# A change to a kernel

A Trainium2 kernel in raw Bass. Each change is traced through the code before it is run; then its result is given, and at the end why.

## The inputs

From the reference program:

~~~python
kernel_name = 'mk_decoder_postln_d1_seqx_r4_0f22d7'
~~~

The reference program's inputs, by name, type and shape:

~~~text
x: float32 [4, 512, 512]
ctx_2048: float32 [4, 512, 512]
L0_attn_conv_w: float32 [8192, 1, 4]
L0_attn_w_qkv: float32 [512, 8192]
L0_attn_w_z: float32 [512, 4096]
L0_attn_w_b: float32 [512, 32]
L0_attn_w_a: float32 [512, 32]
L0_attn_w_out: float32 [4096, 512]
L0_attn_dt_bias: float32 [32]
L0_attn_A_log: float32 [32]
L0_attn_norm_w: float32 [128]
L0_xattn_w: float32 [512]
L0_xattn_u: float32 [512]
L0_ffn_A: float32 [64, 16, 512]
L0_ffn_B: float32 [64, 512, 16]
L0_ffn_W: float32 [512, 512]
L0_ffn_bias: float32 [512]
~~~

## The kernel

This version passes the check below. Parts that the changes do not touch are left out, as marked.

~~~python
from contextlib import ExitStack
import numpy as np
import concourse.bass as bass
from concourse import mybir
F32 = mybir.dt.float32
F32R = mybir.dt.float32r
ALU = mybir.AluOpType
ACT = mybir.ActivationFunctionType
AXX = mybir.AxisListType.X
B, S, D = 4, 512, 512
HV, HK, DH = 32, 16, 128
HJ = HV // HK
C = 128
NC = S // C
KT = D // 128
TAPS = 4
NT = B * NC
NA, NR, TOPK = 64, 16, 4
AR = NA * NR
Q = 32
NS = HK * NC
DIAG = 16 * 128 + 16
UNIT = 8 * DIAG
# ... lines 24 to 36 stand in the diff
    yst by_token stats2 rstd2 x2 turned2 x2T
    arrows sq vec n2 m8 i8 idx pick route chosen v zz
    biased zT_in zT base product sum stats3 rstd3 yn""".split()
def decoder_kernel(nc, a, out):
    with ExitStack() as ctx:
        t, names = {}, []
        def sb(scope, name, *shape, dtype=F32):
# ... lines 44 to 49 left out
        dram = lambda name, shape: nc.dram_tensor(name, shape, F32, kind="Internal").ap()
        scratch = {"decay": dram("decay_scratch", (HV, B * S)), "ends": dram("ends_scratch", (HV, NT)),
                   "x_hi": dram("x_hi_scratch", (NC, 128, KT * B * C)), "x_lo": dram("x_lo_scratch", (NC, 128, KT * B * C)),
                   "M": dram("M_scratch", (8 * UNIT + DIAG,)), "T": dram("T_scratch", (8 * 128 * Q + 16 * Q + 16,))}
        banks = [ctx.enter_context(nc.psum_tensor(f"bank{i}", [128, 512], F32)) for i in range(8)]
        sb(ctx, "acc", 128, B, NC, D)
# ... lines 56 to 62 stand in the diff
            for name, size in (("N16", 272), ("T16", 272), ("prods", 512), ("W16", 64)):
                sb(attn, name, 64, size)
            with ExitStack() as prep:
                sb(prep, "wab", 128, KT, 2 * HV)
                sb(prep, "xT", 128, NC, KT, B, C)
                sb(prep, "stack", 2 * HV, B * S)
                for name in ("yrow", "ex", "wr", "lg"):
                    sb(prep, name, HV, B * S)
                for name in ("dt", "negA"):
                    sb(prep, name, HV, 1)
                sb(prep, "ends", HV, NT)
                for name in ("xs_hi", "xs_lo"):
                    sb(prep, name, 128, NC, KT, B, C, dtype=F32R)
# ... lines 76 to 90 stand in the diff
                             ("xn0", D), ("xn1", D), *((f"{n}{i}", S + 1) for n in "opq" for i in range(2)),
                             *((f"{n}{i}", S) for n in ("d1_", "d2_", "d3_", "d4_", "ev") for i in range(2)),
                             ("ffn_A", KT, AR), ("ffn_B", 8, D), ("ffn_W", KT, D), ("bias", D), ("iota", NA),
                             ("y0", D), ("y1", D), ("yst0", KT, C), ("yst1", KT, C),
                             *((f"x2_{i}", D) for i in range(NC)), *((f"x2T{i}", KT, C) for i in range(NC)),
                             ("z0", AR), ("z1", AR), ("zT", 8, C), ("vec0", AR), ("vec1", AR), ("n2", NA), ("m8", 8), ("idx", 8),
                             ("route", NA), ("v", NR), ("sn0", 16), ("sn1", 16), ("sm0", 16), ("sm1", 16)):
            sb(ctx, name, 128, *shape)
        sb(ctx, "i8", 128, 8, dtype=mybir.dt.uint32)
        tail(nc, a, t, banks, out, sems(ctx, TAIL_SEMS))
def setup(nc, a, t, banks, scratch, on):
    stack, yrow, ex, wr, lg, negA = (t[n] for n in ("stack", "yrow", "ex", "wr", "lg", "negA"))
    chunks = lambda r: r[:].rearrange("p (n c) -> p n c", c=C)
    def sync(sp):
# ... lines 105 to 114 left out
        for c in range(NC):
            for n, part in enumerate(("hi", "lo")):
                sp.wait_ge(on["x_split"], 2 * c + n + 1)
                sp.dma_start(scratch[f"x_{part}"][c], t[f"xs_{part}"][:, c].rearrange("p k b t -> p (k b t)").bitcast(F32)).then_inc(on["d_scratch"], 16)
        sp.wait_ge(on["others"], 1)
        sp.dma_start(scratch["decay"], ex[:]).then_inc(on["d_scratch"], 16)
        sp.wait_ge(on["ends"], 1)
        sp.dma_start(scratch["ends"], t["ends"][:]).then_inc(on["d_scratch"], 16)
        sp.wait_ge(on["zeroed"], 1)
        sp.dma_start(scratch["T"][0:8 * 128 * Q].rearrange("(p n) -> p n", p=128), t["U0"][:, 0:2, :].rearrange("p u s -> p (u s)")).then_inc(on["d_scratch"], 16)
        sp.wait_ge(on["d_in"], 64)
        sp.wait_ge(on["d_scratch"], 48 + 32 * NC)
    def gpsimd(pool):
        pool.memset(t["half"][:], 0.5).then_inc(on["ones"], 1)
        for name in ("U0", "U1", "T64", "T16"):
            pool.memset(t[name][:], 0.0).then_inc(on["zeroed"], 1)
        pool.wait_ge(on["zeroed"], 4)
        pool.memset(t["T16"][:].rearrange("p (i e) -> p i e", e=17)[:, :, 0], 1.0).then_inc(on["ones"], 1)
    def tensor(pe):
        pe.wait_ge(on["d_first"], 64)
        for b in range(B):
            for k in range(KT):
                mm = pe.matmul(banks[b][0:64, :], lhsT=t["wab"][:, k, :], rhs=t["xT"][:, :, k, b, :], start=k == 0, stop=k == KT - 1)
            mm.then_inc(on["ab"], 1)
        pe.wait_ge(on["cums"], 1)
        pe.wait_ge(on["betas"], B)
        pe.wait_ge(on["d_in"], 64)
        for n in range(NT):
            mm = pe.transpose(banks[4 + n // 8][:, (n % 8) * 64:(n % 8) * 64 + 64], stack[:, n * C:(n + 1) * C], t["eye4"][0:64, 0, 0:64])
            if n % 8 == 7:
                mm.then_inc(on["tokens"], 1)
    def scalar(act):
        act.wait_ge(on["d_first"], 64)
        for c in range(NC):
            act.activation(t["xs_hi"][:, c], t["xT"][:, c], ACT.Copy).then_inc(on["x_split"], 1)
            act.wait_ge(on["x_split"], 2 * c + 2)
        for b in range(B):
            s = slice(b * S, (b + 1) * S)
            act.wait_ge(on["ab"], b + 1)
            act.wait_ge(on["d_first"], 64)
            act.activation(yrow[:, s], banks[b][0:HV, :], ACT.Identity, bias=t["dt"][:]).then_inc(on["yrow"], 1)
            act.activation(stack[HV:2 * HV, s], banks[b][HV:2 * HV, :], ACT.Sigmoid).then_inc(on["betas"], 1)
        act.wait_ge(on["yrow"], B)
        act.activation(ex[:], yrow[:], ACT.Abs).then_inc(on["exs"], 1)
        act.wait_ge(on["exs"], 1)
        act.activation(ex[:], ex[:], ACT.Exp, scale=-1.0).then_inc(on["exs"], 1)
        act.activation(negA[:], negA[:], ACT.Exp).then_inc(on["exs"], 1)
        act.wait_ge(on["w_plus"], 1)
        act.activation(lg[:], wr[:], ACT.Ln).then_inc(on["ln"], 1)
        act.wait_ge(on["gates"], 9)
        act.activation(ex[:], yrow[:], ACT.Exp, scale=negA[:]).then_inc(on["exs"], 1)
        for h in range(2):
            act.wait_ge(on["tokens"], h + 1)
            act.activation(t["tok"][:, 2 * h:2 * h + 2, :, :].rearrange("p b c n -> p (b c n)"), banks[4 + h][:],
                           ACT.Copy).then_inc(on["tok_copied"], 1)
    def vector(dve):
        tiny = stack[0:HV, :]
        for c in range(NC):
            dve.wait_ge(on["x_split"], 2 * c + 1)
            dve.tensor_tensor(t["xs_lo"][:, c], t["xT"][:, c], t["xs_hi"][:, c], ALU.subtract).then_inc(on["x_split"], 1)
        dve.wait_ge(on["exs"], 2)
        dve.tensor_scalar(wr[:], ex[:], 1.0, None, ALU.add).then_inc(on["w_plus"], 1)
        dve.wait_ge(on["exs"], 3)
        dve.tensor_scalar(negA[:], negA[:], -1.0, None, ALU.mult).then_inc(on["gates"], 1)
        dve.wait_ge(on["ln"], 1)
        dve.tensor_scalar(wr[:], wr[:], -1.0, None, ALU.add).then_inc(on["gates"], 1)
        dve.wait_ge(on["gates"], 2)
        dve.tensor_scalar(tiny, wr[:], 0.0, None, ALU.is_equal).then_inc(on["gates"], 1)
        dve.wait_ge(on["gates"], 3)
        dve.tensor_tensor(wr[:], wr[:], tiny, ALU.add).then_inc(on["gates"], 1)
        dve.wait_ge(on["gates"], 4)
        dve.tensor_tensor(lg[:], lg[:], tiny, ALU.add).then_inc(on["gates"], 1)
        dve.wait_ge(on["gates"], 5)
        dve.reciprocal(wr[:], wr[:]).then_inc(on["gates"], 1)
        dve.wait_ge(on["gates"], 6)
        dve.tensor_tensor(lg[:], lg[:], wr[:], ALU.mult).then_inc(on["gates"], 1)
        dve.wait_ge(on["gates"], 7)
        dve.tensor_tensor(lg[:], lg[:], ex[:], ALU.mult).then_inc(on["gates"], 1)
        dve.wait_ge(on["gates"], 8)
        dve.scalar_tensor_tensor(out=yrow[:], in0=yrow[:], scalar=0.0, in1=lg[:], op0=ALU.max, op1=ALU.add).then_inc(on["gates"], 1)
        dve.memset(wr[:], 0.0).then_inc(on["gates"], 1)
        dve.wait_ge(on["gates"], 10)
        dve.wait_ge(on["exs"], 4)
        dve.tensor_copy(chunks(wr)[:, :, 0:1], chunks(ex)[:, :, 0:1]).then_inc(on["gates"], 1)
        dve.wait_ge(on["gates"], 11)
        dve.memset(chunks(ex)[:, :, 0:1], 0.0).then_inc(on["others"], 1)
        dve.wait_ge(on["others"], 1)
        dve.tensor_tensor_scan(stack[0:HV, :], ex[:], wr[:], 0.0, ALU.mult, ALU.add).then_inc(on["cums"], 1)
        dve.wait_ge(on["cums"], 1)
        dve.tensor_copy(t["ends"][:].rearrange("p (c b) -> p b c", c=NC),
                        stack[0:HV, :].rearrange("p (b c s) -> p b c s", b=B, c=NC)[:, :, :, C - 1]).then_inc(on["ends"], 1)
# ... lines 206 to 211 left out
def attention(nc, a, t, banks, scratch, on):
    decay_rows = scratch["decay"].rearrange("(h j) (b c s) -> c h j b s", j=HJ, b=B, c=NC)
    ends_rows = scratch["ends"].rearrange("(h j) (c b) -> c h j b", j=HJ, b=B)
    tok = t["tok"][:].rearrange("p b c (k h j) -> p b c k h j", k=2, j=HJ)
# ... lines 216 to 218 left out
    lo, hi = slice(0, 64), slice(64, 128)
    below = t["level"][:].unsqueeze(1).broadcast_to([128, 8, Q])
    N16, T16, prods, W16 = (t[n] for n in ("N16", "T16", "prods", "W16"))
    diagonal = lambda x, n: x[:].rearrange("p (b e) -> p b e", e=17 * n)[:, :, 0:16 * n].rearrange("p b (r c) -> p b r c", c=16)
    M_units = scratch["M"][0:8 * UNIT].rearrange("(u x) -> u x", u=8)[:, 0:128 * 128].rearrange("u (s t) -> s u t", s=128)
    M_diagonal = lambda h: scratch["M"][h * DIAG:h * DIAG + 8 * UNIT].rearrange("(b x) -> b x", x=2 * DIAG)[:, 0:16 * 128].rearrange(
        "b (s t) -> b s t", t=128)[:, :, 0:16]
    T_diagonal = lambda h: scratch["T"][h * (16 * Q + 16):h * (16 * Q + 16) + 8 * 128 * Q].rearrange("(b x) -> b x", x=Q * Q)[:, 0:16 * Q].rearrange(
# ... lines 227 to 239 stand in the diff
    def sync(sp):
        def fetch_w(h, k):
# ... lines 242 to 253 stand in the diff
            if 0 <= p < NS and p % NC == 0:
                if p:
                    sp.wait_ge(on["tap"], 12 * p)
                sp.dma_start(t["convw"][:], a["conv_w"][p // NC]).then_inc(on["d_conv"], 16)
            if 0 <= s < NS:
                for half in range(2):
                    sp.wait_ge(on["M"], 2 * s + half + 1)
                    sp.dma_start(M_units[:, 4 * half:4 * half + 4], M8[:, 4 * half:4 * half + 4]).then_inc(on["d_M"], 16)
                sp.wait_ge(on["d_M"], 32 * (s + 1))
                for h in range(2):
# ... lines 264 to 271 stand in the diff
                for h in range(2):
# ... lines 273 to 283 stand in the diff
                    sp.wait_ge(on["z"], 2 * n)
                for part in ("hi", "lo"):
                    sp.dma_start(t[f"x_{part}"][:].rearrange("p k b t -> p (k b t)").bitcast(F32), scratch[f"x_{part}"][n % NC]).then_inc(on["d_x"], 16)
# ... lines 287 to 292 stand in the diff
                if k == 0:
                    if s:
                        pe.wait_ge(on["xf"], s)
                    pe.wait_ge(on["silu"], 4 * s + 2)
                elif s:
                    pe.wait_ge(on["U_done"], s)
                for b in range(B):
                    mm = pe.transpose(solve_bank(k)[:, b * C:(b + 1) * C], two("kq", s)[:, b, k, :], eye)
# ... lines 301 to 310 left out
        def by_token(s):
            for j in range(HJ):
                pe.wait_ge(on["P"], 2 * s + j + 1)
# ... lines 314 to 317 left out
        def x_part(s, n):
# ... lines 319 to 322 left out
            else:
                pe.wait_ge(on["Tc"], s + 1)
# ... lines 325 to 331 left out
            mm.then_inc(on["X"], 1)
        def y_part(s, n):
            y8 = blocks8(solve_bank(1))
            pe.wait_ge(on["Xc"], 2 * s + n + 1)
            pe.wait_ge(on["Uc"], 2 * s + n + 1)
# ... lines 337 to 341 left out
            mm.then_inc(on["Y"], 1)
        def join_a(s):
            x64 = by_unit(solve_bank(0))
            pe.wait_ge(on["T64"], s + 1)
            for u in range(8):
                mm = pe.matmul(x64[hi, u], lhsT=M8[lo, u, hi], rhs=T64[:, u, :], start=True, stop=True)
            mm.then_inc(on["XF"], 1)
        def join_b(s):
            u64, U = by_unit(solve_bank(1)), two("U", s)
            pe.wait_ge(on["xf"], s + 1)
            pe.wait_ge(on["Y4_read"], s + 1)
            for u in range(8):
                mm = pe.matmul(u64[lo, u], lhsT=xf[hi, u, :], rhs=U[hi, u, hi], start=True, stop=True)
            mm.then_inc(on["UF"], 1)
        def read(s):
            if s % NC == 0:
                return
            kq = two("kq", s)
            for half in range(2):
                pe.wait_ge(on["acc"], 4 * (s - 1) + half + 1)
                if half == 0:
# ... lines 363 to 369 stand in the diff
                mm.then_inc(on["KS"], 1)
            for half in range(2):
                pe.wait_ge(on["acc"], 4 * (s - 1) + half + 3)
                for i in range(2):
                    b = 2 * half + i
                    mm = pe.matmul(banks[6 + half][:, i * 256:(i + 1) * 256], lhsT=kq[:, b, 1, :], rhs=St[:, b], start=True, stop=True)
                mm.then_inc(on["QS"], 1)
        def delta(s):
            rhs, U = R if s % NC else two("Vn", s), two("U", s)
            for half in range(2):
                if s % NC:
                    pe.wait_ge(on["R"], 2 * later(s) + half + 1)
                else:
                    if s:
                        pe.wait_ge(on["acc"], 4 * (s - 1) + half + 1)
                    pe.wait_ge(on["Vn"], 2 * s + 2)
                pe.wait_ge(on["U_done"], s + 1)
# ... lines 387 to 389 left out
                mm.then_inc(on["TR"], 1)
        def output(s):
            P = two("P", s)
            for half in range(2):
                if s % NC:
                    pe.wait_ge(on["O_state"], 2 * later(s) + half + 1)
                elif s:
                    pe.wait_ge(on["acc"], 4 * (s - 1) + half + 3)
                pe.wait_ge(on["Dl"], 2 * s + half + 1)
                pe.wait_ge(on["P"], 2 * s + 2)
                for i in range(4):
                    b, j = divmod(4 * half + i, HJ)
# ... lines 402 to 410 stand in the diff
                mm.then_inc(on["SD"], 1)
        def turn(s):
            for j in range(HJ):
                pe.wait_ge(on["og"], 2 * s + j + 1)
                pe.wait_ge(on["on"], s + 1)
                for b in range(B):
                    mm = pe.transpose(banks[6 + j][:, b * C:(b + 1) * C], R[:, b, j], eye)
# ... lines 418 to 431 stand in the diff
                pe.wait_ge(on["y"], 4 * s + j - 1)
            elif s:
                pe.wait_ge(on["z_read"], 2 * (s - 1) + j + 1)
            if j == 0:
                pe.wait_ge(on["d_x"], 32 * (s + 1))
                pe.wait_ge(on["w_lo"], 4 * (s // NC) + 4)
            for i, (k, p, q) in enumerate(TERMS):
# ... lines 439 to 450 left out
        for r in range(-2, NS):
            state, solve, ahead = r >= 0, 0 <= r + 1 < NS, r + 2 < NS
# ... lines 453 to 497 left out
            if state:
                out(r, 3)
    def scalar(act):
        def lengths_kq(s):
            K = two("K", s)
            for k in range(2):
# ... lines 504 to 517 stand in the diff
                act.wait_ge(on["v_turned"], 2 * s + j + 1)
                act.wait_ge(on["nk"], s + 1)
                if s >= 2:
                    act.wait_ge(on["TR"], 2 * (s - 2) + 2)
                for b in range(B):
                    op = act.activation(two("Vn", s)[:, b, j], solve_bank(j)[:, b * C:(b + 1) * C], ACT.Copy, scale=nk(s)[:, b:b + 1])
                op.then_inc(on["Vn"], 1)
        def join_a(s):
            act.wait_ge(on["XF"], s + 1)
            if s:
                act.wait_ge(on["UF"], s)
            act.activation(xf[hi].rearrange("p u s -> p (u s)"), solve_bank(0)[hi, :], ACT.Copy, scale=-1.0).then_inc(on["xf"], 1)
        def join_b(s):
            act.wait_ge(on["UF"], s + 1)
            act.activation(two("U", s)[lo, :, hi], by_unit(solve_bank(1))[lo], ACT.Copy).then_inc(on["U_done"], 1)
        def read(s):
            if s % NC == 0:
                return
            for half in range(2):
                act.wait_ge(on["QS"], 2 * later(s) + half + 1)
                act.wait_ge(on["cum"], s + 1)
                act.wait_ge(on["on"], s)
                for i in range(4):
                    u = 4 * half + i
                    op = act.activation(O[:, u // HJ, u % HJ], banks[6 + half][:, i * C:(i + 1) * C], ACT.Copy, scale=cum(s)[:, u:u + 1])
                op.then_inc(on["O_state"], 1)
        def delta(s):
            for half in range(2):
                act.wait_ge(on["TR"], 2 * s + half + 1)
# ... lines 547 to 553 stand in the diff
                op.then_inc(on["Dl"], 1)
        def update(s):
# ... lines 556 to 569 stand in the diff
                op = act.activation(De[:, u // HJ, u % HJ], O[:, u // HJ, u % HJ], ACT.Square, accum_out=t["ss"][:, u:u + 1])
            op.then_inc(on["ss"], 1)
        def normed(s):
            act.wait_ge(on["ron"], s + 1)
            act.wait_ge(on["TR"], 2 * s + 2)
            if s:
                act.wait_ge(on["on_turned"], 2 * s)
            for u in range(8):
                op = act.activation(R[:, u // HJ, u % HJ], O[:, u // HJ, u % HJ], ACT.Copy, scale=t["ron"][:, u:u + 1])
            op.then_inc(on["on"], 1)
        def turn(s):
            for j in range(HJ):
# ... lines 582 to 588 stand in the diff
            act.wait_ge(on["proj"], 4 * s + j + 1)
            act.wait_ge(on["halo"], 4 * s + j + 1)
            act.activation(xb[:, :, TAPS - 1:], bank[:].rearrange("p (b t) -> p b t", b=B), ACT.Copy).then_inc(on["xb"], 1)
            act.wait_ge(on["d_conv"], 16 * (s // NC + 1))
            if s:
                act.wait_ge(on["silu"], 4 * s + j - 3)
            act.activation(y, bank[:], ACT.Copy, scale=t["convw"][:, j, TAPS - 1:]).then_inc(on["y"], 1)
        def silu(s, j):
            kq, y3 = two("kq", s), t["conv"][:, j].rearrange("p (b t) -> p b t", b=B)
            act.wait_ge(on["tap"], 12 * s + 3 * j + 3)
            if j < 2:
                if s >= 2:
                    act.wait_ge(on["gram"], 2 * (s - 2) + 2)
                    if (s - 2) % NC:
                        act.wait_ge(on["QS"], 2 * (later(s - 2) + 1))
# ... lines 604 to 609 left out
        def gate(s, half):
            act.wait_ge(on["z"], 2 * s + half + 1)
            if s >= 2:
                act.wait_ge(on["og"], 2 * (s - 2) + 2)
            act.activation(two("sz", s)[:, 2 * half:2 * half + 2].rearrange("p b j d -> p (b j d)"), banks[half][:],
                           ACT.Silu).then_inc(on["z_read"], 1)
        def split(s, k):
            if s % NC == 0:
                if s:
                    act.wait_ge(on["z"], 2 * s)
                act.wait_ge(on[f"d_w{k % 2}"], 16 * (2 * (s // NC) + k // 2 + 1))
                act.activation(t["w_hi"][:, k], t["w_raw"][:, k % 2], ACT.Copy).then_inc(on["w_hi"], 1)
        for r in range(-3, NS):
            state, solve, ahead, fresh = r >= 0, 0 <= r + 1 < NS, 0 <= r + 2 < NS, r + 3 < NS
# ... lines 624 to 629 left out
            if state:
                delta(r)
            if solve:
                by_token(r + 1)
            if ahead:
# ... lines 635 to 640 stand in the diff
                lengths(r)
            if ahead:
                project(r + 2, 2)
                silu(r + 2, 1)
                project(r + 2, 3)
# ... lines 646 to 651 stand in the diff
            if state:
                turn(r)
            if ahead:
                gate(r + 2, 1)
            if fresh:
                split(r + 3, 0)
            if solve:
                join_a(r + 1)
            if fresh:
                split(r + 3, 1)
                split(r + 3, 2)
            if solve:
                join_b(r + 1)
            if fresh:
                split(r + 3, 3)
    def vector(dve):
# ... lines 668 to 674 stand in the diff
                dve.tensor_copy(by2(last(s))[:, :, j], t["E"][:, j, :, C - 1]).then_inc(on["last"], 1)
        def read(s):
            if s % NC == 0:
                return
            for half in range(2):
                dve.wait_ge(on["KS"], 2 * later(s) + half + 1)
                dve.wait_ge(on["Vn"], 2 * s + 2)
                dve.wait_ge(on["ncum"], s + 1)
                dve.wait_ge(on["on_turned"], 2 * s)
# ... lines 684 to 687 left out
                op.then_inc(on["R"], 1)
        def gram(s):
            h, c = divmod(s, NC)
            dve.wait_ge(on["squares"], 2 * s + 2)
            if s >= 2:
                dve.wait_ge(on["ron"], s - 1)
                dve.wait_ge(on["Vn"], 2 * (s - 2) + 2)
            dve.tensor_scalar(n2(s), t["sums"][:], EPS_NORM, None, ALU.add).then_inc(on["n2"], 1)
            dve.wait_ge(on["n2"], s + 1)
            dve.reciprocal(r2(s), n2(s)).then_inc(on["r2"], 1)
            dve.tensor_copy(by2(cum(s)), tok[:, :, c, 0, h]).then_inc(on["cum"], 1)
            dve.wait_ge(on["r2"], s + 1)
            dve.tensor_tensor(by2(cf(s)), tok[:, :, c, 1, h], r2(s)[:, 0:4].unsqueeze(2).broadcast_to([128, B, HJ]), ALU.mult).then_inc(on["cf"], 1)
            dve.wait_ge(on["cum"], s + 1)
            dve.tensor_scalar(ncum(s), cum(s), -1.0, None, ALU.mult).then_inc(on["ncum"], 1)
            dve.tensor_scalar(by2(wq(s)), r2(s)[:, 4:8].unsqueeze(2).broadcast_to([128, B, HJ]), 1.0 / DH, None, ALU.mult).then_inc(on["wq"], 1)
            for half in range(2):
                b4 = solve_bank(half)[:].rearrange("p (b k s) -> p b k s", b=2, k=2)
                dve.wait_ge(on["gram"], 2 * s + half + 1)
                if half == 0:
                    dve.wait_ge(on["cf"], s + 1)
                    dve.wait_ge(on["E"], 2 * s + 2)
                    if s:
                        dve.wait_ge(on["XF"], s)
# ... lines 712 to 714 left out
                        op = dve.scalar_tensor_tensor(out=t["M"][:, b, j], in0=b4[:, i, 0], scalar=cf(s)[:, 2 * b + j:2 * b + j + 1],
                                                      in1=t["E"][:, j, b], op0=ALU.mult, op1=ALU.mult)
                op.then_inc(on["M"], 1)
            for half in range(2):
                b4 = solve_bank(half)[:].rearrange("p (b k s) -> p b k s", b=2, k=2)
                if half == 0 and s >= 2:
                    dve.wait_ge(on["PD"], 2 * (s - 2) + 2)
                for j in range(HJ):
                    op = dve.tensor_tensor(two("P", s)[:, 2 * half:2 * half + 2, j], b4[:, :, 1], t["E"][:, j, 2 * half:2 * half + 2], ALU.mult)
                op.then_inc(on["P"], 1)
        def base(s):
            done = lambda n: dve.wait_ge(on["base"], STEPS * s + n)
# ... lines 727 to 729 left out
            dve.tensor_scalar(T2[:, :, 1, 0], N2[:, :, 0, 1], -1.0, None, ALU.mult).then_inc(on["base"], 1)
            dve.tensor_scalar(T4[:, :, 2:4, 1], N4[:, :, 1, 2:4], -1.0, None, ALU.mult).then_inc(on["base"], 1)
            done(1)
            dve.scalar_tensor_tensor(out=pairs(0), in0=N4[:, :, 1, 2:4], scalar=-1.0, in1=T4[:, :, 1, 0].unsqueeze(2).broadcast_to([64, 4, 2]),
                                     op0=ALU.mult, op1=ALU.mult).then_inc(on["base"], 1)
            done(3)
            dve.scalar_tensor_tensor(out=T4[:, :, 2:4, 0], in0=N4[:, :, 0, 2:4], scalar=-1.0, in1=pairs(0),
                                     op0=ALU.mult, op1=ALU.add).then_inc(on["base"], 1)
            done(4)
            dve.tensor_tensor(pairs(1), T4[:, :, 2, 0:2], T4[:, :, 3, 2].unsqueeze(2).broadcast_to([64, 4, 2]), ALU.mult).then_inc(on["base"], 1)
            done(5)
            dve.tensor_tensor(T4[:, :, 3, 0:2], T4[:, :, 3, 0:2], pairs(1), ALU.add).then_inc(on["base"], 1)
            for m, first in ((4, 6), (8, 14)):
# ... lines 743 to 748 left out
                for b in range(count):
                    done(first)
                    dve.tensor_tensor(terms(b), wide(N2m[:, b, up, down].rearrange("p k i -> p i k"), 2),
                                      wide(T2m[:, b, up, up].rearrange("p k j -> p j k"), 1), ALU.mult).then_inc(on["base"], 1)
                for b in range(count):
                    done(first + b + 1)
                    dve.tensor_reduce(W(b), terms(b), AXX, ALU.add, negate=True).then_inc(on["base"], 1)
                for b in range(count):
                    done(first + count + b + 1)
                    dve.tensor_tensor(terms(b), wide(T2m[:, b, down, down], 2), wide(W(b).rearrange("p k j -> p j k"), 1),
                                      ALU.mult).then_inc(on["base"], 1)
                for b in range(count):
                    done(first + 2 * count + b + 1)
                    dve.tensor_reduce(T2m[:, b, down, up], terms(b), AXX, ALU.add).then_inc(on["base"], 1)
        def x_part(s, n):
# ... lines 764 to 766 left out
            else:
                dve.wait_ge(on["Tc"], s + 1)
            dve.transpose(Uc[:], Tc[:]).then_inc(on["Uc"], 1)
            dve.wait_ge(on["X"], 2 * s + n + 1)
# ... lines 771 to 775 left out
            op.then_inc(on["Xc"], 1)
        def y_part(s, n):
            y8, U = blocks8(solve_bank(1)), two("U", s)
            if n == 0:
                dve.wait_ge(on["Y"], 2 * s + 1)
                dve.wait_ge(on["Uc"], 2 * s + 1)
                dve.tensor_tensor(Tc[:], Tc[:], y8, ALU.add).then_inc(on["Tc"], 1)
                return
            dve.wait_ge(on["Tc"], s + 1)
            if s:
                dve.wait_ge(on["XF"], s)
            dve.tensor_copy(T64[0:Q, :, 0:Q], Tc[0:Q])
            dve.tensor_copy(T64[Q:2 * Q, :, Q:2 * Q], Tc[Q:2 * Q])
            dve.wait_ge(on["Y"], 2 * s + 2)
            dve.tensor_copy(T64[Q:2 * Q, :, 0:Q], y8[Q:2 * Q]).then_inc(on["T64"], 1)
            dve.wait_ge(on["Uc"], 2 * s + 2)
            if s >= 2:
                dve.wait_ge(on["TR"], 2 * (s - 2) + 2)
# ... lines 794 to 797 left out
            op.then_inc(on["Y4_read"], 1)
        def output(s):
            for half in range(2):
                o2 = O[:, 2 * half:2 * half + 2].rearrange("p b j d -> p (b j d)")
                z2 = two("sz", s)[:, 2 * half:2 * half + 2].rearrange("p b j d -> p (b j d)")
                bank = banks[6 + half]
                dve.wait_ge(on["PD"], 2 * s + half + 1)
                if s % NC:
                    dve.wait_ge(on["O_state"], 2 * later(s) + half + 1)
                    dve.tensor_tensor(o2, bank[:], o2, ALU.add).then_inc(on["O_sum"], 1)
                    dve.wait_ge(on["O_sum"], 2 * later(s) + half + 1)
                    dve.wait_ge(on["z_read"], 2 * s + 2)
                    dve.tensor_tensor(o2, o2, z2, ALU.mult).then_inc(on["og"], 1)
                else:
                    dve.wait_ge(on["z_read"], 2 * s + 2)
                    if s:
# ... lines 814 to 823 stand in the diff
                    b, j = divmod(4 * half + i, HJ)
                    op = dve.scalar_tensor_tensor(out=St[:, b, j], in0=St[:, b, j], scalar=two("ends", s)[:, j, b:b + 1],
                                                  in1=banks[4 + half][:, i * C:(i + 1) * C], op0=ALU.mult, op1=ALU.add)
                op.then_inc(on["S_next"], 1)
        def factors(s):
            f = t["f"]
            dve.wait_ge(on["ss"], s + 1)
            dve.wait_ge(on["wq"], s + 1)
            if s:
                dve.wait_ge(on["ron"], s)
            dve.tensor_tensor(f[:], t["ss"][:], wq(s), ALU.mult).then_inc(on["f"], 1)
            dve.wait_ge(on["f"], 4 * s + 1)
            dve.tensor_scalar(f[:], f[:], 1.0 / DH, EPS_NORM, ALU.mult, ALU.add).then_inc(on["f"], 1)
            dve.wait_ge(on["f"], 4 * s + 2)
            dve.reciprocal(f[:], f[:]).then_inc(on["f"], 1)
            dve.wait_ge(on["f"], 4 * s + 3)
            dve.tensor_tensor(f[:], f[:], wq(s), ALU.mult).then_inc(on["f"], 1)
# ... lines 841 to 846 stand in the diff
                n = 12 * s + 3 * j + i
                if i == 0:
                    dve.wait_ge(on["y"], 4 * s + j + 1)
                else:
                    dve.wait_ge(on["tap"], n)
                dve.scalar_tensor_tensor(out=y3, in0=xb[:, :, i:i + C], scalar=t["convw"][:, j, i:i + 1], in1=y3,
                                         op0=ALU.mult, op1=ALU.add).then_inc(on["tap"], 1)
        def split(s, k):
            if s % NC == 0:
                dve.wait_ge(on["w_hi"], 4 * (s // NC) + k + 1)
                dve.tensor_tensor(t["w_lo"][:, k], t["w_raw"][:, k % 2], t["w_hi"][:, k], ALU.subtract).then_inc(on["w_lo"], 1)
        for r in range(-3, NS):
            state, solve, ahead, fresh = r >= 0, 0 <= r + 1 < NS, 0 <= r + 2 < NS, r + 3 < NS
# ... lines 860 to 877 left out
                taps(r + 2, 2)
                taps(r + 2, 3)
            if solve:
                x_part(r + 1, 0)
            if fresh:
# ... lines 883 to 888 stand in the diff
                out(r, 0)
            if fresh:
                split(r + 3, 1)
            if state:
                out(r, 1)
            if fresh:
                split(r + 3, 2)
# ... lines 896 to 898 left out
            if fresh:
                split(r + 3, 3)
    def gpsimd(pool):
        def gram(s):
            pool.wait_ge(on["n2"], s + 1)
            if s >= 2:
# ... lines 905 to 910 stand in the diff
                if s:
                    pool.wait_ge(on["ss"], s)
                for i in range(4):
# ... lines 914 to 919 stand in the diff
                pool.wait_ge(on["on"], s)
            pool.tensor_tensor(t["ron"][:], t["f"][:], t["half"][:], ALU.pow).then_inc(on["ron"], 1)
        def project(s, j):
            xb, halo, n = t["xb"][:, j], t["halo"][:, j], 4 * s + j
            if s:
                pool.wait_ge(on["tap"], 3 * (n - 4) + 3)
                pool.wait_ge(on["save"], n - 3)
            if s % NC == 0:
                pool.memset(xb[:, :, 0:TAPS - 1], 0.0).then_inc(on["halo"], 1)
            else:
                pool.tensor_copy(xb[:, :, 0:TAPS - 1], halo).then_inc(on["halo"], 1)
            pool.wait_ge(on["xb"], n + 1)
            pool.wait_ge(on["halo"], n + 1)
            pool.tensor_copy(halo, xb[:, :, C:C + TAPS - 1]).then_inc(on["save"], 1)
        for r in range(-2, NS):
            state, solve, ahead = r >= 0, 0 <= r + 1 < NS, r + 2 < NS
# ... lines 936 to 938 left out
                project(r + 2, 0)
            if state:
                delta(r)
            if ahead:
                project(r + 2, 1)
# ... lines 944 to 950 stand in the diff
        block.scalar(scalar)
        block.vector(vector)
        block.tensor(tensor)
def tail(nc, a, t, banks, out, on):
# ... lines 955 to 966 left out
    def sync(sp):
        def fetch(i):
            if i >= KT:
                sp.wait_ge(on["Ev"], i - KT + 1)
            sp.dma_start(t["ctx"][:, i % KT, :], ctxT[:, i % KT, i // KT, :]).then_inc(on[f"d_ctx{i % KT}"], 16)
# ... lines 972 to 988 left out
    def tensor(pe):
        def norm1(i):
            bank = banks[i % NC]
# ... lines 992 to 1027 left out
        def base(i):
# ... lines 1029 to 1056 left out
    def scalar(act):
# ... lines 1058 to 1067 left out
        def sums(i):
# ... lines 1069 to 1112 left out
    def vector(dve):
# ... lines 1114 to 1144 left out
        def sums(i):
# ... lines 1146 to 1259 left out
    def gpsimd(pool):
# ... lines 1261 to 1274 left out
        def sums(i):
# ... lines 1276 to 1338 left out
def kernel(x, ctx_2048, L0_attn_conv_w, L0_attn_w_qkv, L0_attn_w_z, L0_attn_w_b, L0_attn_w_a, L0_attn_w_out,
# ... lines 1340 to 1353 left out
    row, col = np.arange(128)[:, None] % Q, np.arange(Q)[None, :]
    level = np.stack([-((row // (2 * m) == col // (2 * m)) & (row % (2 * m) >= m) & (col % (2 * m) < m)).astype(np.float32)
# ... lines 1356 to 1377 left out
~~~

## The check

Each version is built for the chip and then run in the instruction-level simulator with its race detector on. The run must end, and the outputs must be finite and agree with the reference within bounds. A version can fail by a data race, a semaphore race, a deadlock, NaN or inf, wrong values, a read of memory that it has not written, or a refusal by the build. The simulator fills memory that was never written with NaN and refuses most reads of bytes that still belong to an earlier tile.

## Change 1, to the kernel above

~~~diff
--- before.py
+++ after.py
@@ -24,13 +24,15 @@
 STEPS = 18
 EPS_NORM, EPS_LN = 1e-6, 1e-5
 OLD = -1e38
-TERMS = [(k, a, b) for k in range(KT) for a, b in (("hi", "hi"), ("hi", "lo"), ("lo", "hi"))]
-SETUP_SEMS = "d_first d_in d_scratch x_split ones zeroed cleared ab yrow exs w_plus ln gates cums others ends betas tokens tok_copied".split()
+PAIRS = (("hi", "hi"), ("hi", "lo"), ("lo", "hi"))
+TERMS = [(k, a, b) for k in range(KT) for a, b in PAIRS]
+OUT_TERMS = [(j, a, b) for j in range(HJ) for a, b in PAIRS]
+SETUP_SEMS = "d_first d_in d_scratch x_split ones zeroed ab yrow exs w_plus ln gates cums others ends betas tokens tok_copied".split()
 ATTENTION_SEMS = """d_x d_w0 d_w1 d_conv d_decay d_ends d_wout d_M d_N d_T d_Tc
     w_hi w_lo proj halo xb y save tap silu z z_read
     E last kq_turned K_read squares n2 r2 nk cum cf ncum wq gram M P v_turned Vn
-    base Tc Uc X Xc Y T64 U_diag Y4_read XF xf UF U_done
-    KS R QS O_state TR Dl De PD O_sum og SD S_first S_next ss f ron on on_turned onT out_proj acc""".split()
+    base Tc Uc X Xc Y T64 Y4_read XF xf UF U_done
+    KS R QS O_state TR Dl De PD O_sum og SD S_first S_next ss f ron on on_turned onT_hi onT_lo wout_hi wout_lo out_proj acc""".split()
 TAIL_SEMS = """d_wkv d_ffn d_ctx0 d_ctx1 d_ctx2 d_ctx3 d_out0 d_out1 fills
     stats1 rstd1 xn1 turned1 x1T
     o d1 A2 d2 E2 m d3 A d4 E ev q p Ap Ev num Aq den rden y yk
@@ -56,7 +58,7 @@
         sb(ctx, "eye4", 128, 4, 128)
         sb(ctx, "half", 128, 8)
         with ExitStack() as attn:
-            for name, *shape in (("level", Q), ("tok", B, NC, 2 * HV), ("normw", 1), ("convw", 4, TAPS), ("wout", HJ, D),
+            for name, *shape in (("level", Q), ("tok", B, NC, 2 * HV), ("normw", 1), ("convw", 4, TAPS), ("wout_raw", D),
                                  ("U0", 8, 128), ("U1", 8, 128)):
                 sb(attn, name, 128, *shape)
             sb(attn, "T64", 64, 8, 64)
@@ -76,15 +78,16 @@
                 setup(nc, a, t, banks, scratch, sems(prep, SETUP_SEMS))
             for name, *shape in (("kq0", B, 2, C), ("kq1", B, 2, C), ("vT", HJ, B, C), ("sz0", B, HJ, DH), ("sz1", B, HJ, DH),
                                  ("xb", 4, B, C + TAPS - 1), ("conv", 4, B * C), ("halo", 4, B, TAPS - 1),
-                                 ("w_raw", 2, 6, 128), ("decay", HJ, B, C), ("E", HJ, B, C),
-                                 ("M", B, HJ, C), ("P0", B, HJ, C), ("P1", B, HJ, C), ("sums", 8), ("junk", 8, C), ("small0", 64),
+                                 ("w_raw", 2, 6, 128), ("E", HJ, B, C),
+                                 ("M", B, HJ, C), ("P0", B, HJ, C), ("P1", B, HJ, C), ("sums", 8), ("small0", 64),
                                  ("small1", 64), ("K0", B, DH), ("K1", B, DH), ("Vn0", B, HJ, DH), ("Vn1", B, HJ, DH),
                                  ("ends0", HJ, B), ("ends1", HJ, B),
                                  ("Tc", 8, Q), ("Uc", 8, Q), ("Xc", 8, Q), ("xf", 8, 64), ("S", B, HJ, DH), ("R", B, HJ, DH),
-                                 ("Dl", B, HJ, DH), ("De", B, HJ, DH), ("O", B, HJ, DH), ("onT", HJ, B, C),
+                                 ("Dl", B, HJ, DH), ("De", B, HJ, DH), ("O", B, HJ, DH),
                                  ("ss", 8), ("f", 8), ("ron", 8)):
                 sb(attn, name, 128, *shape)
-            for name, *shape in (("x_hi", KT, B, C), ("x_lo", KT, B, C), ("w_hi", KT, 6, 128), ("w_lo", KT, 6, 128)):
+            for name, *shape in (("x_hi", KT, B, C), ("x_lo", KT, B, C), ("w_hi", KT, 6, 128), ("w_lo", KT, 6, 128),
+                                 ("wout_hi", HJ, D), ("wout_lo", HJ, D), ("onT_hi", HJ, B, C), ("onT_lo", HJ, B, C)):
                 sb(attn, name, 128, *shape, dtype=F32R)
             attention(nc, a, t, banks, scratch, sems(attn, ATTENTION_SEMS))
         for name, *shape in (("x1T", KT, B, S), ("ctx", KT, S), ("wkv_w", KT), ("wkv_u", KT), ("mhalf", 8), ("stats0", 16), ("stats1", 16),
@@ -227,13 +230,16 @@
         "b (t s) -> b t s", s=Q)[:, :, 0:16]
     T_blocks = scratch["T"][0:8 * 128 * Q].rearrange("(u p s) -> p u s", u=8, s=Q)
     M8 = t["M"][:].rearrange("p b j s -> p (b j) s")
-    Tc, Uc, Xc, T64, xf, St, R, Dl, De, O, onT = (t[n] for n in ("Tc", "Uc", "Xc", "T64", "xf", "S", "R", "Dl", "De", "O", "onT"))
+    Tc, Uc, Xc, T64, xf, St, R, Dl, De, O = (t[n] for n in ("Tc", "Uc", "Xc", "T64", "xf", "S", "R", "Dl", "De", "O"))
     small = lambda s: t[f"small{s % 2}"]
     of = lambda s, n, w=8: small(s)[:, n:n + w]
     n2, r2, nk = (lambda s: of(s, 0)), (lambda s: of(s, 8)), (lambda s: of(s, 16, 4))
     cf, cum, ncum, wq, last = (lambda s: of(s, 24)), (lambda s: of(s, 32)), (lambda s: of(s, 40)), (lambda s: of(s, 48)), (lambda s: of(s, 56))
     two = lambda name, s: t[f"{name}{s % 2}"]
     later = lambda s: 3 * (s // NC) + s % NC - 1
+    grows = lambda s: s % NC < NC - 1
+    grown = lambda s: 3 * (s // NC) + min(s % NC, 3)
+    scaled = lambda s: 2 * (s // NC) + min(max(s % NC - 1, 0), 2)
     solve_bank = lambda n: banks[2 + n % 2]
     blocks8 = lambda bank: bank[:, 0:256].rearrange("p (u s) -> p u s", u=8)
     by_unit = lambda bank: bank[:].rearrange("p (u s) -> p u s", u=8)
@@ -242,12 +248,14 @@
             if 4 * h + k >= 2:
                 sp.wait_ge(on["w_lo"], 4 * h + k - 1)
             sp.dma_start(t["w_raw"][:, k % 2], a["w_proj"][h, :, k]).then_inc(on[f"d_w{k % 2}"], 16)
+        def fetch_wout(h, j):
+            if h + j:
+                sp.wait_ge(on["wout_lo"], HJ * h + j)
+            sp.dma_start(t["wout_raw"][:], a["w_out"][h, :, j]).then_inc(on["d_wout"], 16)
         for r in range(-3, NS):
             s, p, n, i = r + 1, r + 2, r + 3, r
             if 0 <= i and i % NC == 0:
-                if i:
-                    sp.wait_ge(on["out_proj"], 4 * i)
-                sp.dma_start(t["wout"][:], a["w_out"][i // NC]).then_inc(on["d_wout"], 16)
+                fetch_wout(i // NC, 0)
             if n < NS and n % NC == 0:
                 fetch_w(n // NC, 0)
                 fetch_w(n // NC, 1)
@@ -264,8 +272,8 @@
                     sp.dma_start(N16[32 * h:32 * h + 32, 0:256].rearrange("p (s t) -> p s t", t=16), M_diagonal(h)).then_inc(on["d_N"], 16)
             if 0 <= p < NS:
                 if p:
-                    sp.wait_ge(on["E"], 2 * p)
-                sp.dma_start(t["decay"][:].rearrange("p j b s -> p j (b s)"),
+                    sp.wait_ge(on["P"], 2 * p)
+                sp.dma_start(t["E"][:].rearrange("p j b s -> p j (b s)"),
                              decay_rows[p % NC, p // NC].partition_broadcast(128)).then_inc(on["d_decay"], 16)
             if 0 <= s < NS:
                 sp.wait_ge(on["base"], STEPS * (s + 1))
@@ -273,11 +281,13 @@
                     sp.dma_start(T_diagonal(h), T16[32 * h:32 * h + 32, 0:256].rearrange("p (t s) -> p t s", s=16)).then_inc(on["d_T"], 16)
                 sp.wait_ge(on["d_T"], 32 * (s + 1))
                 sp.dma_start(Tc[:], T_blocks).then_inc(on["d_Tc"], 16)
+            if 0 <= i and i % NC == 0:
+                fetch_wout(i // NC, 1)
             if 0 <= p < NS:
                 if p >= 2:
                     sp.wait_ge(on["S_first"], 2 * ((p - 2) // NC + 1))
-                    if later(p - 2) + 1 > 0:
-                        sp.wait_ge(on["S_next"], 2 * (later(p - 2) + 1))
+                    if scaled(p - 1):
+                        sp.wait_ge(on["S_next"], 2 * scaled(p - 1))
                 sp.dma_start(two("ends", p)[:], ends_rows[p % NC, p // NC].partition_broadcast(128)).then_inc(on["d_ends"], 16)
             if n < NS:
                 if n:
@@ -287,6 +297,7 @@
             if n < NS and n % NC == 0:
                 fetch_w(n // NC, 2)
                 fetch_w(n // NC, 3)
+        sp.wait_ge(on["d_ends"], 16 * NS)
     def tensor(pe):
         def turn_kq(s):
             for k in range(2):
@@ -363,7 +374,7 @@
                     pe.wait_ge(on["silu"], 4 * s + 2)
                     pe.wait_ge(on["S_first"], 2 * (s // NC + 1))
                     if s % NC > 1:
-                        pe.wait_ge(on["S_next"], 2 * (later(s - 1) + 1))
+                        pe.wait_ge(on["S_next"], 2 * scaled(s))
                 for i in range(2):
                     b = 2 * half + i
                     mm = pe.matmul(banks[4 + half][:, i * 256:(i + 1) * 256], lhsT=kq[:, b, 0, :], rhs=St[:, b], start=True, stop=True)
@@ -402,9 +413,11 @@
                     mm = pe.matmul(banks[6 + half][:, i * C:(i + 1) * C], lhsT=P[:, b, j], rhs=Dl[:, b, j], start=True, stop=True)
                 mm.then_inc(on["PD"], 1)
         def update(s):
+            if not grows(s):
+                return
             for half in range(2):
-                pe.wait_ge(on["De"], 2 * s + half + 1)
-                pe.wait_ge(on["K_read"], s + 1)
+                pe.wait_ge(on["De"], 2 * grown(s) + half + 1)
+                pe.wait_ge(on["K_read"], grown(s) + 1)
                 for i in range(2):
                     b = 2 * half + i
                     mm = pe.matmul(banks[4 + half][:, i * 256:(i + 1) * 256], lhsT=two("K", s)[:, b], rhs=De[:, b], start=True, stop=True)
@@ -418,14 +431,17 @@
                 mm.then_inc(on["on_turned"], 1)
         def out(s, b):
             if b < 2:
-                if s % NC:
-                    pe.wait_ge(on["S_next"], 2 * later(s) + b + 1)
+                if s % NC == 0:
+                    pe.wait_ge(on["S_first"], 2 * (s // NC) + b + 1)
+                elif grows(s):
+                    pe.wait_ge(on["S_next"], 2 * scaled(s) + b + 1)
                 else:
-                    pe.wait_ge(on["S_first"], 2 * (s // NC) + b + 1)
-            pe.wait_ge(on["onT"], 2 * s + 2)
-            pe.wait_ge(on["d_wout"], 16 * (s // NC + 1))
-            for j in range(HJ):
-                mm = pe.matmul(banks[4 + b][:], lhsT=onT[:, j, b, :], rhs=t["wout"][:, j, :], start=j == 0, stop=j == 1)
+                    pe.wait_ge(on["Dl"], 2 * s + b + 1)
+            pe.wait_ge(on["onT_lo"], 2 * s + 2)
+            pe.wait_ge(on["wout_lo"], HJ * (s // NC + 1))
+            for i, (j, p, q) in enumerate(OUT_TERMS):
+                mm = pe.matmul(banks[4 + b][:], lhsT=t[f"onT_{p}"][:, j, b, :], rhs=t[f"wout_{q}"][:, j, :], start=i == 0,
+                               stop=i == len(OUT_TERMS) - 1)
             mm.then_inc(on["out_proj"], 1)
         def project(s, j):
             if j >= 2:
@@ -504,14 +520,16 @@
                 bank = solve_bank(k)
                 act.wait_ge(on["kq_turned"], 2 * s + k + 1)
                 if k == 0:
-                    if s >= 2:
-                        act.wait_ge(on["SD"], 2 * (s - 2) + 2)
-                    act.activation(K[:].rearrange("p b d -> p (b d)"), bank[:], ACT.Copy).then_inc(on["K_read"], 1)
+                    if grows(s):
+                        if s >= 2 and grown(s - 1):
+                            act.wait_ge(on["SD"], 2 * grown(s - 1))
+                        act.activation(K[:].rearrange("p b d -> p (b d)"), bank[:], ACT.Copy).then_inc(on["K_read"], 1)
                     if s:
                         act.wait_ge(on["n2"], s)
+                    act.wait_ge(on["K_read"], grown(s + 1))
                 for b in range(B):
-                    n = 4 * k + b
-                    op = act.activation(t["junk"][:, n], bank[:, b * C:(b + 1) * C], ACT.Square, accum_out=t["sums"][:, n:n + 1])
+                    n, row = 4 * k + b, bank[:, b * C:(b + 1) * C]
+                    op = act.activation(row, row, ACT.Square, accum_out=t["sums"][:, n:n + 1])
                 op.then_inc(on["squares"], 1)
         def by_token(s):
             for j in range(HJ):
@@ -547,7 +565,7 @@
                 act.wait_ge(on["cf"], s + 1)
                 if s:
                     act.wait_ge(on["PD"], 2 * s)
-                    act.wait_ge(on["De"], 2 * s)
+                    act.wait_ge(on["De"], 2 * grown(s))
                 for i in range(4):
                     u = 4 * half + i
                     op = act.activation(Dl[:, u // HJ, u % HJ], banks[4 + half][:, i * C:(i + 1) * C], ACT.Copy, scale=cf(s)[:, u:u + 1])
@@ -556,14 +574,14 @@
             if s % NC:
                 return
             for half in range(2):
-                act.wait_ge(on["SD"], 2 * s + half + 1)
+                act.wait_ge(on["SD"], 2 * grown(s) + half + 1)
                 if s:
                     act.wait_ge(on["QS"], 2 * (later(s - 1) + 1))
                 act.activation(St[:, 2 * half:2 * half + 2].rearrange("p b j d -> p (b j d)"), banks[4 + half][:],
                                ACT.Copy).then_inc(on["S_first"], 1)
         def lengths(s):
             act.wait_ge(on["og"], 2 * s + 2)
-            act.wait_ge(on["SD"], 2 * s + 2)
+            act.wait_ge(on["SD"], 2 * grown(s + 1))
             if s:
                 act.wait_ge(on["f"], 4 * (s - 1) + 1)
             for u in range(8):
@@ -582,7 +600,13 @@
                 act.wait_ge(on["on_turned"], 2 * s + j + 1)
                 if s:
                     act.wait_ge(on["out_proj"], 4 * s)
-                act.activation(onT[:, j].rearrange("p b s -> p (b s)"), banks[6 + j][:], ACT.Copy, scale=t["normw"][:]).then_inc(on["onT"], 1)
+                act.activation(t["onT_hi"][:, j].rearrange("p b s -> p (b s)"), banks[6 + j][:], ACT.Copy,
+                               scale=t["normw"][:]).then_inc(on["onT_hi"], 1)
+        def split_wout(h, j):
+            if h:
+                act.wait_ge(on["out_proj"], 4 * NC * h)
+            act.wait_ge(on["d_wout"], 16 * (HJ * h + j + 1))
+            act.activation(t["wout_hi"][:, j], t["wout_raw"][:], ACT.Copy).then_inc(on["wout_hi"], 1)
         def project(s, j):
             bank = banks[j % 2]
             xb, y = t["xb"][:, j], t["conv"][:, j]
@@ -635,6 +659,8 @@
                 project(r + 2, 1)
             if state:
                 update(r)
+                if r % NC == 0:
+                    split_wout(r // NC, 0)
             if ahead:
                 silu(r + 2, 0)
             if state:
@@ -646,6 +672,8 @@
                 silu(r + 2, 2)
             if state:
                 normed(r)
+                if r % NC == 0:
+                    split_wout(r // NC, 1)
             if ahead:
                 gate(r + 2, 0)
                 silu(r + 2, 3)
@@ -668,7 +696,7 @@
         def decays(s):
             dve.wait_ge(on["d_decay"], 16 * (s + 1))
             for j in range(HJ):
-                dve.tensor_tensor_scan(t["E"][:, j].rearrange("p b s -> p (b s)"), t["decay"][:, j].rearrange("p b s -> p (b s)"),
+                dve.tensor_tensor_scan(t["E"][:, j].rearrange("p b s -> p (b s)"), t["E"][:, j].rearrange("p b s -> p (b s)"),
                                        t["eye4"][:].rearrange("p b s -> p (b s)"), 0.0, ALU.mult, ALU.add).then_inc(on["E"], 1)
             for j in range(HJ):
                 dve.wait_ge(on["E"], 2 * s + j + 1)
@@ -814,10 +842,10 @@
                         dve.wait_ge(on["on"], s)
                     dve.tensor_tensor(o2, bank[:], z2, ALU.mult).then_inc(on["og"], 1)
         def update(s):
-            if s % NC == 0:
+            if s % NC == 0 or not grows(s):
                 return
             for half in range(2):
-                dve.wait_ge(on["SD"], 2 * s + half + 1)
+                dve.wait_ge(on["SD"], 2 * grown(s) + half + 1)
                 dve.wait_ge(on["QS"], 2 * (later(s) + 1))
                 dve.wait_ge(on["d_ends"], 16 * (s + 1))
                 for i in range(4):
@@ -841,6 +869,14 @@
         def out(s, b):
             dve.wait_ge(on["out_proj"], 4 * s + b + 1)
             dve.tensor_tensor(t["acc"][:, b, s % NC, :], banks[4 + b][:], t["acc"][:, b, s % NC, :], ALU.add).then_inc(on["acc"], 1)
+        def turn(s):
+            for j in range(HJ):
+                hi_j, lo_j = (t[name][:, j].rearrange("p b s -> p (b s)") for name in ("onT_hi", "onT_lo"))
+                dve.wait_ge(on["onT_hi"], 2 * s + j + 1)
+                if s:
+                    dve.wait_ge(on["out_proj"], 4 * s)
+                dve.scalar_tensor_tensor(out=lo_j, in0=banks[6 + j][:], scalar=t["normw"][:], in1=hi_j.bitcast(F32), op0=ALU.mult,
+                                         op1=ALU.subtract).then_inc(on["onT_lo"], 1)
         def taps(s, j):
             xb, y3 = t["xb"][:, j], t["conv"][:, j].rearrange("p (b t) -> p b t", b=B)
             for i in range(TAPS - 1):
@@ -883,6 +919,9 @@
                 split(r + 3, 0)
             if solve:
                 y_part(r + 1, 0)
+            if state:
+                turn(r)
+            if solve:
                 x_part(r + 1, 1)
                 y_part(r + 1, 1)
             if state:
@@ -905,6 +944,8 @@
                 pool.wait_ge(on["Vn"], 2 * (s - 2) + 2)
             pool.tensor_tensor(nk(s), n2(s)[:, 0:4], t["half"][:, 0:4], ALU.pow).then_inc(on["nk"], 1)
         def delta(s):
+            if not grows(s):
+                return
             for half in range(2):
                 pool.wait_ge(on["Dl"], 2 * s + half + 1)
                 pool.wait_ge(on["last"], 2 * s + 2)
@@ -914,6 +955,11 @@
                     u = 4 * half + i
                     op = pool.tensor_scalar(De[:, u // HJ, u % HJ], Dl[:, u // HJ, u % HJ], last(s)[:, u:u + 1], None, ALU.mult)
                 op.then_inc(on["De"], 1)
+        def split_wout(h, j):
+            if h:
+                pool.wait_ge(on["out_proj"], 4 * NC * h)
+            pool.wait_ge(on["wout_hi"], HJ * h + j + 1)
+            pool.tensor_tensor(t["wout_lo"][:, j], t["wout_raw"][:], t["wout_hi"][:, j], ALU.subtract).then_inc(on["wout_lo"], 1)
         def factors(s):
             pool.wait_ge(on["f"], 4 * s + 4)
             if s:
@@ -944,7 +990,11 @@
                 project(r + 2, 2)
                 project(r + 2, 3)
             if state:
+                if r % NC == 0:
+                    split_wout(r // NC, 0)
                 factors(r)
+                if r % NC == 0:
+                    split_wout(r // NC, 1)
     with nc.Block() as block:
         block.sync(sync)
         block.gpsimd(gpsimd)
~~~

### Trace

**Step 1, inventory.**
- Names: OUT_TERMS holds 6 terms. Semaphores `cleared`, `U_diag` and `onT` go; `onT_hi/lo` and `wout_hi/lo` come.
- Buffers: `wout`, `decay`, `junk` and `onT` go; `wout_raw` and F32R `wout_hi/lo`, `onT_hi/lo` come.
- Counters `grows`, `grown`, `scaled`.
- sync: `fetch_wout` twice per head; decay lands in `E` after `P`; new `ends` guard; final `d_ends` wait.
- PE: state read, update and out use the new counts; out does 6 F32R matmuls.
- Scalar: K copied only if `grows`; squares written in place in banks 2/3; delta, update, lengths recounted; turn writes `onT_hi`; `split_wout`.
- Vector: in-place scan on `E`; no state update on each head's last chunk; new `turn`.
- Pool: delta skipped on the last chunk; `split_wout`.

**Step 2, counts.** NC=4. `grown(s)` counts earlier steps with s%4<3: s=0,1,2,3,4,5 gives 0,1,2,3,3,4. `scaled(s)` counts earlier steps with s%4 in {1,2}: s=0..6 gives 0,0,1,2,2,2,3.
- PE `update(4)` waits De ≥ 7, 8 and K_read ≥ 4. Incrementing steps are 0,1,2,4, so these fit.
- PE `read(3)` waits S_next ≥ 4, from steps 1 and 2. `read(6)` waits 6, including step 5.
- `out(5,b)` waits S_next ≥ 4+b+1, correct. `out(3,b)` waits `Dl` ≥ 6+b+1; Scalar delta has then read bank 4+b, its only content in step 3.
- The last step, 63, grows nothing and uses the same branch; SD totals 96, and `lengths(63)` waits 2*grown(64)=96. No wait exceeds its supply.

**Step 3, K and De reuse.** K for s=5 waits SD ≥ 2*grown(4)=6, covering steps 0 to 2; step 3 neither wrote nor read K. K for s=4 waits SD ≥ 2*grown(3)=6, covering step 2. `lengths(3)` squares into De: SD ≥ 6 covers the last reader. `delta(4)` on Pool waits `ss` ≥ 4, so that scratch write is finished. `Dl` at s=4 waits PD ≥ 8 and De ≥ 6. Closed.

**Step 4, is the skipped state needed?** Chunk 3's state would feed chunk 4, but `S_first` overwrites St at s%4==0, after QS ≥ 2*(later(3)+1)=6. PE `read(3)` is therefore complete. Nothing loses a value.

**Step 5, in-place squares.** `act.activation(row, row, ACT.Square, accum_out=...)` writes F32 to PSUM, legal for ScalarE. Could the K copy still be reading the bank? `act.wait_ge(on["K_read"], grown(s + 1))` waits for 1 at s=0, and for 3 at s=3, where no copy exists. The sums are unchanged. Bank reuse by PE lies in omitted lines; `squares` is the only printed signal for the earlier read, and the write carries the same one.

**Step 6, E in place.** Sync waits `P` ≥ 2p. P is the last reader of E in `gram(p-1)`, with the M products and `last` copies ahead of it in Vector's strict FIFO. The scan reads and writes each same address. Could the P wait close a cycle? E was already single, so a correct `decays(p)` already had to follow `gram(p-1)`. Sync has already sent M for step r+1 when it waits, and P(r+1) needs only PD(r-1). At r=-1: p=1 waits P ≥ 2 from `gram(0)`. No cycle.

**Step 7, wout ring.** h=0: fetch 0 freely; Scalar waits d_wout 16 and writes hi; Pool waits wout_hi 1 and writes lo; sync fetch 1 waits wout_lo 1; Scalar waits 32. h=1: fetch 0 waits wout_lo 2; Scalar and Pool wait out_proj 16, all of steps 0 to 3. PE waits wout_lo ≥ 2(h+1), which implies hi.
Does anyone hang? Pool reaches `split_wout(0,0)` after `project(2,3)`, for which Scalar passes `lengths(0)` and `project(2,3)`; neither needs anything sync issues after fetch 1. Pool `factors(0)` follows split 0 and precedes split 1, so `normed(0)` completes before Scalar's second split. Sync's fetch 1 stands behind `base(1)` and Tc; Vector's printed order puts the relevant taps before `x_part`, and their y values come before `normed`. `ends` and x loads behind fetch 1 serve later steps. It drains.

**Step 8, Vector turn.** It waits `onT_hi`, hence Scalar turn, hence PE turn. Vector then does `x_part(r+1,1)`, whose Xc PE `y_part(1)` needs. The PE loop is omitted. However, at r=1 the old Vector `split(4,0)` sits before `y_part(2,0)` and waits on Scalar's split, which sits after Scalar's turn(1). PE turn must thus precede PE `x_part(s,1)`, which needs Tc from `y_part(s,0)`. The new wait is safe in that order.

**Step 9, banks 6 and 7.** Vector reads bank 6+j only after Scalar's increment j; meanwhile Scalar is on the other bank. PE `out(s,2)` and `out(s,3)` write banks 6 and 7 after `onT_lo` ≥ 2s+2. Operands: one PSUM input, one SBUF input, a `[P,1]` SBUF scalar. `onT_lo` WAR: out_proj ≥ 4s. Pool's subtract uses SBUF only. Numerically lo = bank*normw − hi, and hi·hi+hi·lo+lo·hi over j=0,1 has start on the first and stop on the sixth: near fp32.

**Step 10, ends.** `p=5` waits S_next ≥ 4, from update(2), which saw d_ends ≥ 48. Load 3 into `ends1` is then not shown landed by a `d_ends` wait (64), because update(3) vanished. The Trainium skill's DMA page says one queue does not order writes, so this WAW between loads 3 and 5 is a real suspicion. Load 2 after load 0 has the same shape in the passing version: load 2 waits only S_first ≥ 2, which involves no d_ends wait. So in this kernel the checker does not report loads 0 and 2, although no `d_ends` wait stands between them. Readers still wait: update(5) waits 96, and load 7 waits scaled(6)=3, so S_next ≥ 6. The end is drained by `d_ends` 16*NS. A small risk remains.

**Step 11, space, in bytes per partition.** Outer and attn before the block: 32768+2048+32 +128+4096+4+64+2048+8192+2048+1088+1088+2048+256 = 55908. Block F32: kq 8192, vT 4096, sz 8192, xb 8384, conv 8192, halo 192, w_raw 6144, E 4096, M 4096, P 8192, sums and small 544, K 4096, Vn 8192, ends 64, Tc/Uc/Xc 3072, xf 2048, five states 20480, three vectors 96: 98368. F32R: 16384+24576+8192+8192 = 57344. Total 211620. The SBUF page gives about 208 KiB, 212992 bytes. It fits by about 1,200, and 28 bytes of padding on normw do not change that.

**Step 12, removed names.** No printed line uses `cleared`, `U_diag`, `onT`, `junk` or `decay` in the tile sense after the change. Omitted lines cannot be checked.

**Step 13, weighing.** No certain fault stands. The riskiest new access is the DMA into `E`, closed by `sp.wait_ge(on["P"], 2 * p)`. What remains is the `ends1` overwrite and omitted lines. The forecast is a pass.

Verdict before the run: it passes the check (chance of passing: 82 in 100).

### Result

The version passed the check. It also gave the right result on a Trainium2 chip.

## Why change 1 passed

A near version deadlocked:

~~~text
DeadlockException: Deadlock detected!
simulate(): machine quiescent with 17 timeline(s) still parked — deadlock:
  core 0 I-13323: parked on SemWait { wait: SyncWait { sync_type: semaphore, id: 163, ant_name: Some("Y_69"), wait_mode: sem_ge_imm, wait_value: Some(4), wait_reg: None }, receive_overhead_ns: 7 }
  core 0 I-1811: parked on SemWait { wait: SyncWait { sync_type: semaphore, id: 146, ant_name: Some("n2_69"), wait_mode: sem_ge_imm, wait_value: Some(3), wait_reg: None }, receive_overhead_ns: 8 }
[cut]
~~~

From that version to this one:

~~~diff
--- before.py
+++ after.py
@@ -28,9 +28,9 @@
 TERMS = [(k, a, b) for k in range(KT) for a, b in PAIRS]
 OUT_TERMS = [(j, a, b) for j in range(HJ) for a, b in PAIRS]
-SETUP_SEMS = "d_first d_in d_scratch x_split ones zeroed cleared ab yrow exs w_plus ln gates cums others ends betas tokens tok_copied".split()
+SETUP_SEMS = "d_first d_in d_scratch x_split ones zeroed ab yrow exs w_plus ln gates cums others ends betas tokens tok_copied".split()
 ATTENTION_SEMS = """d_x d_w0 d_w1 d_conv d_decay d_ends d_wout d_M d_N d_T d_Tc
     w_hi w_lo proj halo xb y save tap silu z z_read
     E last kq_turned K_read squares n2 r2 nk cum cf ncum wq gram M P v_turned Vn
-    base Tc Uc X Xc Y T64 U_diag Y4_read XF xf UF U_done
+    base Tc Uc X Xc Y T64 Y4_read XF xf UF U_done
     KS R QS O_state TR Dl De PD O_sum og SD S_first S_next ss f ron on on_turned onT_hi onT_lo wout_hi wout_lo out_proj acc""".split()
 TAIL_SEMS = """d_wkv d_ffn d_ctx0 d_ctx1 d_ctx2 d_ctx3 d_out0 d_out1 fills
@@ -920,4 +920,7 @@
             if solve:
                 y_part(r + 1, 0)
+            if state:
+                turn(r)
+            if solve:
                 x_part(r + 1, 1)
                 y_part(r + 1, 1)
@@ -991,4 +994,6 @@
                     split_wout(r // NC, 0)
                 factors(r)
+                if r % NC == 0:
+                    split_wout(r // NC, 1)
     with nc.Block() as block:
         block.sync(sync)
~~~

The tightest new spot is the `onT_lo`/`wout_lo` handshake. PE `out` waits `pe.wait_ge(on["onT_lo"], 2 * s + 2)` and `pe.wait_ge(on["wout_lo"], HJ * (s // NC + 1))`; at s=0 both need 2. In the passing version Vector's call `turn(r)` supplies two `onT_lo` increments per step, and Pool's `split_wout(r // NC, 0)` and `split_wout(r // NC, 1)` supply two `wout_lo` increments per head.

The near version lacks the `turn(r)` call and the second split. So `onT_lo` stays 0 and `wout_lo` stops at 1. PE likely parks in `out(0, 0)`; its wait is in the cut part of the message. The printed `Y_69` wait for 4 fits Vector `y_part(1, 1)`, whose `2 * s + 2` is 4 at s=1: PE never gets to the second `Y`. The `n2_69` wait for 3 fits Pool `gram(2)`, downstream of parked Vector.

The calls also sit safely. Vector `turn` comes after `y_part(r + 1, 0)` and waits for Scalar's `onT_hi` and, from s=1, for `out_proj` at `4 * s`, which Scalar's `turn` has already waited for. Pool's second split follows `factors(r)`, whose `ron` lets Scalar pass `normed(r)` to its own second split. The deciding rule is from the code: a wait needs enough increments from calls that are reached. Each call missing alone was not run.

The trace in hindsight. The forecast was right. Steps 7 and 8 decided it, by following `wout_lo` through both splits and placing Vector `turn` between the y and x parts. Step 2 has false words: bank 4+b at step 3 holds "its only content in step 3". `read(3)` first writes the KS products there, and delta writes there after the `R` wait; the `Dl` wait still covers the last read. These counts recompute: `grown` 0,1,2,3,3,4, SD total 96, and 211620 bytes against about 208 KiB, leaving about 1,200. Step 8's PE order and step 5's bank reuse rest partly on left-out lines. Step 10's guess about `ends1` agrees with the pass; the shared queue alone gives no write order between loads 3 and 5, but between them sync waits on `d_M` for the full count of later stores on that queue.

To carry over. When a change splits an operand into high and low halves on different engines, check that each new helper is actually called, count its increments against the consumer's first wait, and place each call so that no engine waits on work queued behind it.
